# A change to a kernel

A Trainium2 kernel in Tile for eight cores. Each change is traced through the code before it is run; then its result is given, and at the end why.

## The inputs

From the reference program:

~~~python
kernel_name = 'mk_vit_tower_cls_d1_tok_img1024_r4_543267'
~~~

The reference program's inputs, by name, type and shape, before any split over the cores:

~~~text
x: bfloat16 [32, 3, 96, 96]
cls_tok: bfloat16 [1, 1, 256]
L0_tok_cls_token: bfloat16 [1, 1, 256]
L0_tok_cls_pos_embedding: bfloat16 [1, 1, 256]
L0_tok_ln1_g: bfloat16 [768]
L0_tok_ln1_b: bfloat16 [768]
L0_tok_W: bfloat16 [768, 256]
L0_tok_bias: bfloat16 [256]
L0_tok_ln2_g: bfloat16 [256]
L0_tok_ln2_b: bfloat16 [256]
L0_attn_W: bfloat16 [768, 256]
L0_attn_b: bfloat16 [768]
L0_ffn_centroids: bfloat16 [8, 256]
L0_ffn_ln_g: bfloat16 [8, 256]
L0_ffn_ln_b: bfloat16 [8, 256]
L0_ffn_w1: bfloat16 [8, 1024, 256]
L0_ffn_b1: bfloat16 [8, 1024]
L0_ffn_w2: bfloat16 [8, 256, 1024]
L0_ffn_b2: bfloat16 [8, 256]
~~~

## The kernel

This version passes the check below. Lines that stand in the diff are not repeated here, as marked.

~~~python
import numpy as np
import ml_dtypes
from concourse import mybir
import concourse.bass as bass
BF = mybir.dt.bfloat16
F32 = mybir.dt.float32
FR = mybir.dt.float32r
F16 = mybir.dt.float16
OP = mybir.AluOpType
ACTF = mybir.ActivationFunctionType
AX = mybir.AxisListType
G8 = [list(range(8))]
CORES = ("core_a", "core_b", "hbm")
EPS = 1e-5
CAP = 48
NB = CAP // 16
T = 38
def input_shard_spec():
    return {
        "x": (CORES, None, None, None),
        "L0_ffn_ln_g": (CORES, None),
        "L0_ffn_ln_b": (CORES, None),
        "L0_ffn_w1": (CORES, None, None),
        "L0_ffn_b1": (CORES, None),
        "L0_ffn_w2": (CORES, None, None),
        "L0_ffn_b2": (CORES, None),
# ... lines 27 to 38 stand in the diff
    valid = t_of < T
    for i in range(2):
        pe[64 * i + 2:64 * i + 38] = pe36
    nd = np.zeros((2, 128), np.float32)
    for b in range(2):
        nd[b] = valid & ((t_of >= 2) | ((b == 0) & (i_of == 0)))
    dup = lambda b, p: t_of[p] < 2 and not (b == 0 and i_of[p] == 0)
    L = np.zeros((3, 128, 128), np.float32)
    for li, (bs, bd) in enumerate(((0, 0), (0, 1), (1, 1))):
        for p in range(128):
            if not valid[p]:
                continue
            if dup(bd, p):
                if t_of[p] == 1 and bs == 0:
                    L[li, 0, p] = 1.0
                continue
            for q in range(128):
                if nd[bs, q] and (bs < bd or q < p):
                    L[li, q, p] = 1.0
# ... lines 58 to 68 stand in the diff
    patch = (t_of >= 2) & valid
    ind[0, 0:128] = patch
    ind[1, 128:256] = patch
# ... lines 72 to 83 stand in the diff
    ins = {k: v[(slice(None),) * len(v.shape)] for k, v in ins.items()}
    out = outs[0][:, :, :]
    cb_np, cf_np, io_np = _consts()
    cb_d = nc.inline_tensor(cb_np, name="cbf")
# ... lines 88 to 133 stand in the diff
        nc.sync.dma_start(out=io[:], in_=io_d[:, :])
# ... lines 135 to 202 stand in the diff
        WT = sb([128, 2, 768], BF, "WT")
        for c in range(2):
            wps = ps1([128, 768], BF, f"wps{c}")
# ... lines 206 to 224 stand in the diff
        cenc = sb([8, 256], F32, "cenc")
        V.tensor_scalar(cenc[:], cen[:], cenm[:], None, OP.subtract)
        cTp = ps1([128, 2, 8], F32, "cTp")
        for c in range(2):
# ... lines 229 to 415 stand in the diff
        for c in range(2):
            dp = ps1([128, 8 * CAP], F32, f"dp{c}")
            for b in range(2):
                PE.matmul(dp[:], lhsT=xn[b][:, c * 128:(c + 1) * 128], rhs=Pm[b][:], start=(b == 0), stop=(b == 1))
            dst = send[:, :, c * CAP:(c + 1) * CAP]
            src = dp[:].rearrange("p (e j) -> p e j", j=CAP)
            if c == 0:
                V.tensor_copy(dst, src)
            else:
                S.copy(dst, src)
        recv = sb([128, 8, FW], BF, "recv")
        with tc.collective(replica_groups=G8, shared_outs=[recv[:]], sems=1) as cc:
# ... lines 428 to 447 stand in the diff
            else:
                S.activation(hv, fp[:], ACTF.Relu, bias=fb1f[:, f:f + 1])
# ... lines 450 to 456 stand in the diff
                V.tensor_copy(ysend[:, k], yp[:])
            else:
                S.copy(ysend[:, k], yp[:])
        yr = sb([128, NB, 256], BF, "yr")
        with tc.collective(replica_groups=G8, shared_outs=[yr[:]], sems=1) as cc:
# ... lines 462 to 481 stand in the diff
~~~

## The check

Each version is built for the chip and then run in the instruction-level simulator with its race detector on. The run must end, and the outputs must be finite and agree with the reference within bounds. A version can fail by a data race, a semaphore race, a deadlock, NaN or inf, wrong values, a read of memory that it has not written, or a refusal by the build. The simulator fills memory that was never written with NaN and refuses most reads of bytes that still belong to an earlier tile. Tile gives a tile its slot at its first write; tiles of one tag take their slots in the order in which the code first writes them, while other ready work may be reordered; a deadlock over slots is found when the kernel is built.

## Change 1, to the kernel above

~~~diff
--- before.py
+++ after.py
@@ -27,12 +27,11 @@
     }
 def _consts():
     pos = np.arange(36)
-    wx, hy = pos // 6, pos % 6
+    hy, wx = pos // 6, pos % 6
     omega = (1.0 / np.float32(10000.0) ** (np.arange(64, dtype=np.float32) / np.float32(63))).astype(np.float32)
     xx = wx[:, None].astype(np.float32) * omega[None]
     yy = hy[:, None].astype(np.float32) * omega[None]
     pe36 = np.concatenate([np.sin(xx), np.cos(xx), np.sin(yy), np.cos(yy)], 1)
-    order = np.concatenate([[0, 1], 2 + hy * 6 + wx])
     pe = np.zeros((128, 256), np.float32)
     t_of = np.arange(128) % 64
     i_of = np.arange(128) // 64
@@ -58,11 +57,12 @@
     mask = np.zeros((128, T), np.float32)
     maskt = np.zeros((128, T), np.float32)
     delta = np.zeros((128, T), np.float32)
+    s_of = np.arange(T)
     for p in range(128):
         t = t_of[p]
         if t < T:
-            mask[p] = np.where(order[None, :] > order[t], -1e30, 0.0)
-            maskt[p] = np.where(order[t] > order[None, :], -1e30, 0.0)
+            mask[p] = np.where(s_of > t, -1e30, 0.0)
+            maskt[p] = np.where(t > s_of, -1e30, 0.0)
             delta[p, t] = 1.0
     bones = (i_of[:, None] == i_of[None, :]).astype(np.float32)
     ind = np.zeros((128, 256), np.float32)
@@ -72,12 +72,16 @@
     ind[2, 128:256] = t_of == 0
     ind[3, 128:256] = t_of == 1
     ind[4, 128:256] = t_of == 1
-    cb = np.concatenate([np.eye(128), L[0], L[1], L[2], bones, ind, mask, maskt, delta, nd[0][:, None], nd[1][:, None]], 1)
+    row0 = np.zeros((128, 256), np.float32)
+    row0[0, 0:128] = 1.0
+    row0[0, 128:256] = ~valid
+    e256 = np.tile(256.0 * np.arange(8), (128, 1))
+    cb = np.concatenate([np.eye(128), ind, row0, mask, maskt, delta, bones, L[0], L[1], L[2], nd[0][:, None], nd[1][:, None], e256], 1)
     kmask = np.zeros((128, 4), np.float32)
     for p in range(128):
         kmask[p, (p % 64) // 16] = 1.0
-    cf = np.concatenate([pe, kmask, nd.T, np.tile(8.0 - np.arange(8), (128, 1)), np.tile(CAP * np.arange(8.0), (128, 1)), np.eye(128)], 1)
-    io = np.tile(np.arange(8 * CAP), (128, 1))
+    cf = np.concatenate([pe, kmask, (nd.T - 1.0) * 1e4, np.tile(8.0 - np.arange(8), (128, 1)), np.eye(128)], 1)
+    io = np.tile((256 * np.arange(8)[:, None] + np.arange(CAP)[None]).reshape(-1), (128, 1))
     return cb.astype(ml_dtypes.bfloat16), cf.astype(np.float32), io.astype(np.float16)
 def kernel(tc, ins, outs):
     nc = tc.nc
@@ -88,46 +92,51 @@
     cf_d = nc.inline_tensor(cf_np, name="cf32")
     io_d = nc.inline_tensor(io_np, name="cio")
     V, S, P, PE = nc.vector, nc.scalar, nc.gpsimd, nc.tensor
-    with tc.sbuf_pool(name="sb", bufs=1) as pool, tc.psum_pool(name="ps", bufs=4) as pp:
+    with tc.sbuf_pool(name="sb", bufs=1) as pool, tc.psum_pool(name="ps", bufs=8) as pp:
         def sb(shape, dt, name):
             return pool.tile(shape, dt, name=name)
         def ps1(shape, dt, name):
             return pp.tile(shape, dt, name=name, tag="g")
-        def ps2(name):
-            return pp.tile([128, 2, 512], F32, name=name, tag="s2", bufs=2)
         xt = sb([72, 16, 96], BF, "xt")
         xw = sb([72, 6, 16, 16], BF, "xw")
         idb = sb([128, 128], BF, "idb")
         W = sb([128, 2, 3, 256], BF, "W")
         NCB = cb_np.shape[1]
-        cb = sb([128, NCB], BF, "cb")
+        cb = sb([128, NCB - 128], BF, "cb")
         cf = sb([128, cf_np.shape[1]], F32, "cf")
         io = sb([128, 8 * CAP], F16, "io")
         wq = sb([128, 6, 256], BF, "wq")
         w1 = sb([128, 8, 256], BF, "w1")
         w2 = sb([128, 2, 1024], BF, "w2")
-        g1 = sb([128, 2, 3], BF, "g1")
-        b1v = sb([128, 2, 3], BF, "b1v")
+        gb1 = sb([128, 2, 2, 3], BF, "gb1")
         vec5 = sb([5, 256], BF, "vec5")
-        rows = sb([1, 1280], BF, "rows")
+        rows = sb([128, 1280], BF, "rows")
         cen = sb([8, 256], BF, "cen")
         fgb = sb([128, 2, 2], BF, "fgb")
         fb1 = sb([128, 8], BF, "fb1")
+        zb = sb([128, 512], BF, "zb")
+        onesr = sb([128, 128], FR, "onesr")
+        xT = sb([128, 6, 4, 64], FR, "xT")
+        xsq = sb([128, 6, 4, 64], FR, "xsq")
+        gW = sb([128, 6, 258], FR, "gW")
+        V.memset(zb[:], 0.0)
+        V.memset(rows[:], 0.0)
+        S.dma_start(out=gb1[:, 0], in_=ins["L0_tok_ln1_g"].rearrange("(a q c) -> q a c", a=2, c=3))
         nc.sync.dma_start(out=xt[:], in_=ins["x"].rearrange("b c (h p) w -> (b c h) p w", p=16))
-        nc.scalar.dma_start(out=idb[:], in_=cb_d[:, 0:128])
+        nc.sync.dma_start(out=idb[:], in_=cb_d[:, 0:128])
         nc.sync.dma_start(out=W[:], in_=ins["L0_tok_W"].rearrange("(a q c) d -> q a c d", a=2, c=3))
-        nc.scalar.dma_start(out=g1[:], in_=ins["L0_tok_ln1_g"].rearrange("(a q c) -> q a c", a=2, c=3))
-        nc.scalar.dma_start(out=b1v[:], in_=ins["L0_tok_ln1_b"].rearrange("(a q c) -> q a c", a=2, c=3))
-        nc.sync.dma_start(out=cb[:], in_=cb_d[:, :])
+        S.dma_start(out=gb1[:, 1], in_=ins["L0_tok_ln1_b"].rearrange("(a q c) -> q a c", a=2, c=3))
+        S.preload_act_table_set("natural_log_exp_and_others")
+        nc.sync.dma_start(out=cb[:], in_=cb_d[:, 128:NCB])
+        nc.sync.dma_start(out=wq[:], in_=ins["L0_attn_W"].rearrange("(n p) c -> p n c", p=128))
         nc.sync.dma_start(out=cf[:], in_=cf_d[:, :])
-        nc.scalar.dma_start(out=rows[:, 0:256], in_=ins["L0_tok_bias"].unsqueeze(0))
-        nc.scalar.dma_start(out=vec5[0:1], in_=ins["L0_tok_ln2_g"].unsqueeze(0))
-        nc.scalar.dma_start(out=vec5[1:2], in_=ins["L0_tok_ln2_b"].unsqueeze(0))
-        nc.scalar.dma_start(out=vec5[2:3], in_=ins["cls_tok"][0])
-        nc.scalar.dma_start(out=vec5[3:4], in_=ins["L0_tok_cls_token"][0])
-        nc.scalar.dma_start(out=vec5[4:5], in_=ins["L0_tok_cls_pos_embedding"][0])
-        nc.sync.dma_start(out=wq[:], in_=ins["L0_attn_W"].rearrange("(n p) c -> p n c", p=128))
-        nc.sync.dma_start(out=rows[:, 256:1024], in_=ins["L0_attn_b"].unsqueeze(0))
+        P.dma_start(out=rows[0:1, 0:256], in_=ins["L0_tok_bias"].unsqueeze(0))
+        P.dma_start(out=vec5[0:1], in_=ins["L0_tok_ln2_g"].unsqueeze(0))
+        P.dma_start(out=vec5[1:2], in_=ins["L0_tok_ln2_b"].unsqueeze(0))
+        P.dma_start(out=vec5[2:3], in_=ins["cls_tok"][0])
+        P.dma_start(out=vec5[3:4], in_=ins["L0_tok_cls_token"][0])
+        P.dma_start(out=vec5[4:5], in_=ins["L0_tok_cls_pos_embedding"][0])
+        nc.sync.dma_start(out=rows[0:1, 256:1024], in_=ins["L0_attn_b"].unsqueeze(0))
         nc.sync.dma_start(out=cen[:], in_=ins["L0_ffn_centroids"])
         nc.sync.dma_start(out=w1[:], in_=ins["L0_ffn_w1"][0].rearrange("(n p) d -> p n d", p=128))
         nc.sync.dma_start(out=w2[:], in_=ins["L0_ffn_w2"][0].rearrange("(n p) f -> p n f", p=128))
@@ -135,68 +144,117 @@
         nc.sync.dma_start(out=fgb[:, 0, :], in_=ins["L0_ffn_ln_g"][0].rearrange("(n p) -> p n", p=128))
         nc.sync.dma_start(out=fgb[:, 1, :], in_=ins["L0_ffn_ln_b"][0].rearrange("(n p) -> p n", p=128))
         nc.sync.dma_start(out=fb1[:], in_=ins["L0_ffn_b1"][0].rearrange("(n p) -> p n", p=128))
-        nc.sync.dma_start(out=rows[:, 1024:1280], in_=ins["L0_ffn_b2"])
-        o = 128
-        Lm = [cb[:, o + 128 * k:o + 128 * (k + 1)] for k in range(3)]
-        o += 384
-        bones = cb[:, o:o + 128]; o += 128
-        ind = cb[0:5, o:o + 256]; o += 256
-        mask = cb[:, o:o + T]; o += T
-        maskt = cb[:, o:o + T]; o += T
-        delta = cb[:, o:o + T]; o += T
-        ndc = [cb[:, o:o + 1], cb[:, o + 1:o + 2]]
+        nc.sync.dma_start(out=rows[0:1, 1024:1280], in_=ins["L0_ffn_b2"])
+        o = 0
+        def cut(n):
+            nonlocal o
+            o += n
+            return cb[:, o - n:o]
+        ind = cut(256)[0:5]
+        e0 = cut(128)
+        inv0 = cut(128)
+        mask, maskt, delta = cut(T), cut(T), cut(T)
+        bones = cut(128)
+        Lm = [cut(128) for _ in range(3)]
+        ndc = [cut(1), cut(1)]
+        e256 = cut(8)
         pe = cf[:, 0:256]
         kmask = cf[:, 256:260]
-        ndf = cf[:, 260:262]
+        ndb = cf[:, 260:262]
         e8 = cf[:, 262:270]
-        ecap = cf[:, 270:278]
-        idf = cf[:, 278:406]
-        onesr = sb([128, 128], FR, "onesr")
-        P.memset(onesr[:].bitcast(F32), 1.0)
-        onesb = sb([1, 128], BF, "onesb")
-        P.memset(onesb[:], 1.0)
-        xT = sb([128, 6, 4, 64], FR, "xT")
-        xsq = sb([128, 6, 4, 64], FR, "xsq")
-        P.memset(xT[:].bitcast(F32), 0.0)
-        P.memset(xsq[:].bitcast(F32), 0.0)
-        gW = sb([128, 6, 258], FR, "gW")
-        P.memset(gW[:, :, 256:258].bitcast(F32), 1.0)
+        idf = cf[:, 270:398]
+        V.memset(xT[:].rearrange("p c b t -> p (c b) t")[:, :, 0:2].bitcast(F32), 0.0)
+        V.memset(xT[:].rearrange("p c b t -> p (c b) t")[:, :, 38:64].bitcast(F32), 0.0)
+        V.memset(xsq[:].rearrange("p c b t -> p (c b) t")[:, :, 0:2].bitcast(F32), 0.0)
+        V.memset(xsq[:].rearrange("p c b t -> p (c b) t")[:, :, 38:64].bitcast(F32), 0.0)
+        V.memset(onesr[:].bitcast(F32), 1.0)
+        V.memset(gW[:, :, 256:258].bitcast(F32), 1.0)
+        epst = sb([128, 2], F32, "epst")
+        V.memset(epst[:, 0:1], EPS)
+        V.memset(epst[:, 1:2], EPS * EPS)
         Vt = [sb([128, 16, 17], BF, f"Vt{b}") for b in range(2)]
-        att = [sb([128, 256], F32, f"att{b}") for b in range(2)]
+        pat = sb([128, 16, 17], BF, "pat")
+        P.memset(pat[:], 0.0)
+        P.memset(pat[0:1, :, 16:17], 1.0)
         for b in range(2):
             P.memset(Vt[b][:, :, 16:17], 1.0)
-            P.memset(att[b][:], 0.0)
-        xps = ps1([128, 6, 4, 36], BF, "xps")
+        def warm(n, name):
+            d = ps1([128, 512], F32, name)
+            for _ in range(n):
+                PE.matmul(d[:], lhsT=zb[:, 0:128], rhs=zb[:], start=True, stop=True)
+        warm(8, "warm0")
+        xps = [ps1([128, 3, 4, 36], F32, f"xps{a}") for a in range(2)]
         xtv = xt[:].rearrange("q p (w z) -> q w p z", w=6)
-        V.tensor_copy(xw[:, 0:4], xtv[:, 0:4])
-        S.copy(xw[:, 4:6], xtv[:, 4:6])
-        for w in range(6):
-            for a in range(2):
-                PE.transpose(xps[:, a * 3:a * 3 + 3, :, w * 6:w * 6 + 6].rearrange("p c b h -> p b c h"),
-                             xw[:, w, a * 8:a * 8 + 8].rearrange("q p z -> q (p z)"), idb[0:72, 0:72])
+        V.tensor_copy(xw[:, 0:3], xtv[:, 0:3])
+        V.tensor_copy(xw[:, 3:6], xtv[:, 3:6])
+        g1f = sb([128, 6], F32, "g1f")
+        Wv = W[:].rearrange("p a c d -> p (a c) d")
+        b1f = gb1[:, 1].rearrange("p a c -> p (a c)")
+        for a in range(2):
+            for w in range(6):
+                PE.matmul(xps[a][:, :, :, w::6].rearrange("p c b h -> p b c h"), lhsT=xw[:, w, a * 8:a * 8 + 8].rearrange("q p z -> q (p z)"),
+                          rhs=idb[0:72, 0:72], start=True, stop=True)
+            if a == 0:
+                V.tensor_copy(g1f[:], gb1[:, 0].rearrange("p a c -> p (a c)"))
         for k in range(2):
             sl = slice(3 * k, 3 * k + 3)
-            V.tensor_copy(xT[:, sl, :, 2:38], xps[:, sl])
-            S.activation(xsq[:, sl, :, 2:38], xps[:, sl], ACTF.Square)
-        g1f = sb([128, 6], F32, "g1f")
-        V.tensor_copy(g1f[:], g1[:].rearrange("p a c -> p (a c)"))
-        Wv = W[:].rearrange("p a c d -> p (a c) d")
-        for k in range(6):
+            V.tensor_copy(xT[:, sl, :, 2:38], xps[k][:])
+        for k in range(4):
+            S.activation(gW[:, k, 0:256], Wv[:, k], ACTF.Copy, scale=g1f[:, k:k + 1])
+        for k in range(4, 6):
             V.tensor_scalar(gW[:, k, 0:256], Wv[:, k], g1f[:, k:k + 1], None, OP.mult)
-        csp = ps1([128, 2, 256], F32, "csp")
-        for k in range(6):
-            PE.matmul(csp[:, 0], lhsT=onesr[:], rhs=gW[:, k, 0:256], start=(k == 0), stop=(k == 5))
+        for k in range(2):
+            sl = slice(3 * k, 3 * k + 3)
+            S.activation(xsq[:, sl, :, 2:38], xps[k][:], ACTF.Square)
         csb = sb([128, 2, 256], F32, "csb")
         cbp = ps1([128, 256], F32, "cbp")
-        b1f = b1v[:].rearrange("p a c -> p (a c)")
         for k in range(6):
             PE.matmul(cbp[:], lhsT=b1f[:, k:k + 1].broadcast_to([128, 128]), rhs=Wv[:, k], start=(k == 0), stop=False)
-        PE.matmul(cbp[:], lhsT=onesb[:], rhs=rows[:, 0:256], start=False, stop=True)
-        S.copy(csb[:, 0], csp[:, 0])
+        PE.matmul(cbp[:], lhsT=e0, rhs=rows[:, 0:256], start=False, stop=True)
         S.copy(csb[:, 1], cbp[:])
+        csp = ps1([128, 256], F32, "csp")
+        for k in range(6):
+            PE.matmul(csp[:], lhsT=onesr[:], rhs=gW[:, k, 0:256], start=(k == 0), stop=(k == 5))
+        S.copy(csb[:, 0], csp[:])
+        def rsq(dst, var, eps=None, scale=1.0, bias=0.0):
+            S.activation(dst, var, ACTF.Ln, bias=epst[:, 0:1] if eps is None else eps, scale=scale)
+            S.activation(dst, dst, ACTF.Exp, scale=-0.5, bias=bias)
+        def ln_stats(z, name):
+            st = sb([128, 6], F32, name + "st")
+            V.bn_stats(st[:], z)
+            mv = sb([128, 2], F32, name + "mv")
+            V.bn_aggr(mv[:], st[:])
+            return mv
+        R2 = range(2)
+        yps, qps = [], []
+        for b in R2:
+            yp_ = ps1([128, 258], F32, f"yps{b}")
+            for k in range(6):
+                PE.matmul(yp_[:], lhsT=xT[:, k, 2 * b:2 * b + 2].rearrange("p i t -> p (i t)"), rhs=gW[:, k], start=(k == 0), stop=(k == 5))
+            qp_ = ps1([128, 2], F32, f"qps{b}")
+            for k in range(6):
+                PE.matmul(qp_[:], lhsT=xsq[:, k, 2 * b:2 * b + 2].rearrange("p i t -> p (i t)"), rhs=onesr[:, 0:2], start=(k == 0), stop=(k == 5))
+            yps.append(yp_)
+            qps.append(qp_)
         gbp = ps1([128, 2, 256], F32, "gbp")
         PE.matmul(gbp[:, 0], lhsT=ind[:, 0:128], rhs=vec5[:], start=True, stop=True)
         PE.matmul(gbp[:, 1], lhsT=ind[:, 128:256], rhs=vec5[:], start=True, stop=True)
+        z = []
+        for b in R2:
+            nm = sb([128, 1], F32, f"nm{b}")
+            V.tensor_scalar(nm[:], yps[b][:, 256:257], -1.0 / 768, None, OP.mult)
+            msq = sb([128, 1], F32, f"msq{b}")
+            V.tensor_tensor(msq[:], nm[:], nm[:], OP.mult)
+            var = sb([128, 1], F32, f"var{b}")
+            V.scalar_tensor_tensor(var[:], qps[b][:, 0:1], 1.0 / 768, msq[:], OP.mult, OP.subtract)
+            V.tensor_scalar(var[:], var[:], 0.0, None, OP.max)
+            r1 = sb([128, 1], F32, f"r1{b}")
+            rsq(r1[:], var[:])
+            u = sb([128, 256], F32, f"u{b}")
+            V.scalar_tensor_tensor(u[:], csb[:, 0], nm[:], yps[b][:, 0:256], OP.mult, OP.add)
+            zb_ = sb([128, 256], F32, f"z{b}")
+            V.scalar_tensor_tensor(zb_[:], u[:], r1[:], csb[:, 1], OP.mult, OP.add)
+            z.append(zb_)
         GB = sb([128, 2, 256], F32, "GB")
         S.copy(GB[:, 0], gbp[:, 0])
         V.tensor_tensor(GB[:, 1], gbp[:, 1], pe, OP.add)
@@ -206,19 +264,90 @@
             for n in range(6):
                 PE.transpose(wps[:, n * 128:(n + 1) * 128], wq[:, n, c * 128:(c + 1) * 128], idb[:])
             S.copy(WT[:, c], wps[:])
+        drep = sb([128, T, 16], BF, "drep")
+        P.tensor_copy(drep[:], delta.unsqueeze(2).broadcast_to([128, T, 16]))
+        h = []
+        for b in R2:
+            mv = ln_stats(z[b][:], f"l2{b}")
+            r2 = sb([128, 1], F32, f"r2{b}")
+            rsq(r2[:], mv[:, 1:2])
+            w = sb([128, 256], F32, f"wg{b}")
+            V.scalar_tensor_tensor(w[:], z[b][:], mv[:, 0:1], GB[:, 0], OP.subtract, OP.mult)
+            hb = sb([128, 256], F32, f"h{b}")
+            V.scalar_tensor_tensor(hb[:], w[:], r2[:], GB[:, 1], OP.mult, OP.add)
+            h.append(hb)
+        xsT = []
+        for b in R2:
+            mv = ln_stats(h[b][:], f"la{b}")
+            ra = sb([128, 1], F32, f"ra{b}")
+            rsq(ra[:], mv[:, 1:2])
+            nra = sb([128, 1], F32, f"nra{b}")
+            V.scalar_tensor_tensor(nra[:], mv[:, 0:1], -1.0, ra[:], OP.mult, OP.mult)
+            xs0 = sb([128, 256], BF, f"xs0{b}")
+            S.activation(xs0[:], h[b][:], ACTF.Identity, scale=ra[:], bias=nra[:])
+            xp = ps1([128, 2, 128], BF, f"xp{b}")
+            for c in range(2):
+                PE.transpose(xp[:, c], xs0[:, c * 128:(c + 1) * 128], idb[:])
+            xsT_ = sb([128, 2, 128], BF, f"xsT{b}")
+            V.tensor_copy(xsT_[:], xp[:])
+            xsT.append(xsT_)
+        q, km = [], []
+        for b in R2:
+            kp = ps1([128, 2, 128], F32, f"kp{b}")
+            qp = ps1([128, 2, 128], F32, f"qp{b}")
+            for n in (2, 3, 0, 1):
+                dst = (qp if n < 2 else kp)[:, n % 2]
+                for c in range(2):
+                    PE.matmul(dst, lhsT=WT[:, c, n * 128:(n + 1) * 128], rhs=xsT[b][:, c], start=(c == 0), stop=False)
+                PE.matmul(dst, lhsT=rows[:, 256 + n * 128:256 + (n + 1) * 128], rhs=e0, start=False, stop=True)
+            q_ = sb([128, 2, 128], BF, f"q{b}")
+            km_ = sb([128, 4, 2, 128], BF, f"km{b}")
+            S.activation(km_[:, 0], kp[:], ACTF.Copy, scale=kmask[:, 0:1])
+            V.tensor_scalar(km_[:, 2], kp[:], kmask[:, 2:3], None, OP.mult)
+            S.activation(km_[:, 1], kp[:], ACTF.Copy, scale=kmask[:, 1:2])
+            V.tensor_scalar(km_[:, 3], kp[:], kmask[:, 3:4], None, OP.mult)
+            S.copy(q_[:], qp[:])
+            vp = ps1([128, 256], F32, f"vp{b}")
+            for c in range(2):
+                PE.matmul(vp[:], lhsT=xsT[b][:, c], rhs=WT[:, c, 512:768], start=(c == 0), stop=False)
+            PE.matmul(vp[:], lhsT=e0, rhs=rows[:, 768:1024], start=False, stop=True)
+            S.copy(Vt[b][:, :, 0:16], vp[:].rearrange("p (h d) -> p h d", d=16))
+            q.append(q_)
+            km.append(km_)
+        mrep = mask.unsqueeze(1).broadcast_to([128, 8, T])
+        mtrep = maskt.unsqueeze(1).broadcast_to([128, 8, T])
+        PT = [[None, None], [None, None]]
+        for b in R2:
+            for r in range(2):
+                rs = slice(64 * r, 64 * r + 64)
+                sps = ps1([128, 304], F32, f"sps{b}{r}")
+                PE.matmul(sps[:], lhsT=idb[:], rhs=mrep, start=True, stop=False, skip_group_check=True)
+                for hf in range(2):
+                    for i in range(2):
+                        os_ = slice(64 * i, 64 * i + 64)
+                        PE.matmul(sps[os_, hf * 152:hf * 152 + 152], lhsT=q[b][rs, hf, os_], rhs=km[b][rs, :, hf, 64 * i:64 * i + T],
+                                  start=False, stop=(hf == 1), skip_group_check=True)
+                negm = sb([128, 8], BF, f"negm{b}{r}")
+                V.tensor_reduce(negm[:], sps[:].rearrange("p (a s) -> p a s", s=T), AX.X, OP.max, negate=True)
+                stp = ps1([128, 304], F32, f"stp{b}{r}")
+                PE.matmul(stp[:], lhsT=idb[:], rhs=mtrep, start=True, stop=False, skip_group_check=True)
+                for hf in range(2):
+                    for i in range(2):
+                        os_ = slice(64 * i, 64 * i + 64)
+                        for v in range(4):
+                            PE.matmul(stp[os_, hf * 152 + v * T:hf * 152 + (v + 1) * T], lhsT=km[b][rs, v, hf, os_], rhs=q[b][rs, hf, 64 * i:64 * i + T],
+                                      start=False, stop=False, skip_group_check=True)
+                D = sb([128, T, 8], BF, f"D{b}{r}")
+                V.tensor_tensor(D[:], drep[:, :, 0:8], negm[:].unsqueeze(1).broadcast_to([128, T, 8]), OP.mult)
+                PE.matmul(stp[:], lhsT=bones, rhs=D[:].rearrange("p t a -> p a t"), start=False, stop=True, skip_group_check=True)
+                PT_ = sb([128, 8, T], BF, f"PT{b}{r}")
+                S.activation(PT_[:].rearrange("p a t -> p (a t)"), stp[:], ACTF.Exp, scale=0.25)
+                PT[b][r] = PT_
+        fgf = sb([128, 2, 2], F32, "fgf")
+        P.tensor_copy(fgf[:], fgb[:])
+        w1u = sb([128, 2, 1024], BF, "w1u")
         w1T = sb([128, 2, 1024], BF, "w1T")
-        for c in range(2):
-            wp1 = ps1([128, 1024], BF, f"w1p{c}")
-            for n in range(8):
-                PE.transpose(wp1[:, n * 128:(n + 1) * 128], w1[:, n, c * 128:(c + 1) * 128], idb[:])
-            S.copy(w1T[:, c], wp1[:])
         w2T = sb([128, 8, 256], BF, "w2T")
-        for h in range(2):
-            wp2 = ps1([128, 4, 256], BF, f"w2p{h}")
-            for n in range(4):
-                for c in range(2):
-                    PE.transpose(wp2[:, n, c * 128:(c + 1) * 128], w2[:, c, (h * 4 + n) * 128:(h * 4 + n + 1) * 128], idb[:])
-            S.copy(w2T[:, h * 4:h * 4 + 4], wp2[:])
         cenm = sb([8, 1], F32, "cenm")
         V.tensor_reduce(cenm[:], cen[:], AX.X, OP.add)
         V.tensor_scalar(cenm[:], cenm[:], 1.0 / 256, None, OP.mult)
@@ -229,187 +358,71 @@
             PE.transpose(cTp[:, c], cenc[:, c * 128:(c + 1) * 128], idf[0:8, 0:8])
         cT = sb([128, 2, 8], F32, "cT")
         V.tensor_copy(cT[:], cTp[:])
-        fgf = sb([128, 2, 2], F32, "fgf")
-        V.tensor_copy(fgf[:], fgb[:])
-        fb1f = sb([128, 8], F32, "fb1f")
-        V.tensor_copy(fb1f[:], fb1[:])
-        epst = sb([128, 1], F32, "epst")
-        P.memset(epst[:], EPS)
-        S.preload_act_table_set("natural_log_exp_and_others")
-        def rsq(dst, var):
-            S.activation(dst, var, ACTF.Ln, bias=epst[:])
-            S.activation(dst, dst, ACTF.Exp, scale=-0.5)
-        def rstd_of(var, name, mulv=None):
-            r = sb([128, 1], F32, name)
-            rsq(r[:], var)
-            return r
-        def ln_stats(z, name):
-            st = sb([128, 6], F32, name + "st")
-            V.bn_stats(st[:], z)
-            mv = sb([128, 2], F32, name + "mv")
-            V.bn_aggr(mv[:], st[:])
-            return mv
-        h = []
-        rawp = None
-        raws = sb([128, 2, 8], F32, "raws")
-        rstd3 = sb([128, 2], F32, "rstd3")
-        xn, base = [], []
-        for b in range(2):
-            yps = ps1([128, 258], F32, f"yps{b}")
-            qps = ps1([128, 2], F32, f"qps{b}")
-            for k in range(6):
-                PE.matmul(yps[:], lhsT=xT[:, k, 2 * b:2 * b + 2].rearrange("p i t -> p (i t)"), rhs=gW[:, k], start=(k == 0), stop=(k == 5))
-            for k in range(6):
-                PE.matmul(qps[:], lhsT=xsq[:, k, 2 * b:2 * b + 2].rearrange("p i t -> p (i t)"), rhs=onesr[:, 0:2], start=(k == 0), stop=(k == 5))
-            nm = sb([128, 1], F32, f"nm{b}")
-            V.tensor_scalar(nm[:], yps[:, 256:257], -1.0 / 768, None, OP.mult)
-            msq = sb([128, 1], F32, f"msq{b}")
-            V.tensor_tensor(msq[:], nm[:], nm[:], OP.mult)
-            var = sb([128, 1], F32, f"var{b}")
-            V.scalar_tensor_tensor(var[:], qps[:, 0:1], 1.0 / 768, msq[:], OP.mult, OP.subtract)
-            V.tensor_scalar(var[:], var[:], 0.0, None, OP.max)
-            r1 = rstd_of(var[:], f"r1{b}")
-            u = sb([128, 256], F32, f"u{b}")
-            V.scalar_tensor_tensor(u[:], csb[:, 0], nm[:], yps[:, 0:256], OP.mult, OP.add)
-            z = sb([128, 256], F32, f"z{b}")
-            V.scalar_tensor_tensor(z[:], u[:], r1[:], csb[:, 1], OP.mult, OP.add)
-            mv = ln_stats(z[:], f"l2{b}")
-            r2 = rstd_of(mv[:, 1:2], f"r2{b}")
-            w = sb([128, 256], F32, f"w{b}")
-            V.scalar_tensor_tensor(w[:], z[:], mv[:, 0:1], GB[:, 0], OP.subtract, OP.mult)
-            hb = sb([128, 256], F32, f"h{b}")
-            V.scalar_tensor_tensor(hb[:], w[:], r2[:], GB[:, 1], OP.mult, OP.add)
-            h.append(hb)
-            mv = ln_stats(hb[:], f"la{b}")
-            ra = rstd_of(mv[:, 1:2], f"ra{b}")
-            xs0 = sb([128, 256], BF, f"xs0{b}")
-            V.tensor_scalar(xs0[:], hb[:], mv[:, 0:1], ra[:], OP.subtract, OP.mult)
-            xp = ps1([128, 2, 128], BF, f"xp{b}")
-            for c in range(2):
-                PE.transpose(xp[:, c], xs0[:, c * 128:(c + 1) * 128], idb[:])
-            xsT = sb([128, 2, 128], BF, f"xsT{b}")
-            V.tensor_copy(xsT[:], xp[:])
-            qk = ps1([128, 4, 128], F32, f"qk{b}")
-            for n in range(4):
-                for c in range(2):
-                    PE.matmul(qk[:, n], lhsT=WT[:, c, n * 128:(n + 1) * 128], rhs=xsT[:, c], start=(c == 0), stop=False)
-                PE.matmul(qk[:, n], lhsT=rows[:, 256 + n * 128:256 + (n + 1) * 128], rhs=onesb[:], start=False, stop=True)
-            q = sb([128, 2, 128], BF, f"q{b}")
-            S.copy(q[:], qk[:, 0:2])
-            k_ = sb([128, 2, 128], BF, f"k{b}")
-            V.tensor_copy(k_[:], qk[:, 2:4])
-            km = sb([128, 4, 2, 128], BF, f"km{b}")
-            for v in range(4):
-                V.tensor_scalar(km[:, v], k_[:], kmask[:, v:v + 1], None, OP.mult)
-            vp = ps1([128, 256], F32, f"vp{b}")
-            for c in range(2):
-                PE.matmul(vp[:], lhsT=xsT[:, c], rhs=WT[:, c, 512:768], start=(c == 0), stop=False)
-            PE.matmul(vp[:], lhsT=onesb[:], rhs=rows[:, 768:1024], start=False, stop=True)
-            S.copy(Vt[b][:, :, 0:16], vp[:].rearrange("p (h d) -> p h d", d=16))
-            sps = ps2(f"sps{b}")
-            stp = ps2(f"stp{b}")
-            mrep = mask.unsqueeze(1).broadcast_to([128, 8, T])
-            mtrep = maskt.unsqueeze(1).broadcast_to([128, 8, T])
+        h1 = []
+        for b in R2:
+            op = ps1([128, 272], F32, f"op{b}")
+            PE.matmul(op[:], lhsT=inv0, rhs=pat[:].rearrange("p h d -> p (h d)"), start=True, stop=False, skip_group_check=True)
             for r in range(2):
-                PE.matmul(sps[:, r, 0:304], lhsT=idb[:], rhs=mrep, start=True, stop=False, skip_group_check=True)
-                PE.matmul(stp[:, r, 0:304], lhsT=idb[:], rhs=mtrep, start=True, stop=False, skip_group_check=True)
-            for r in range(2):
-                rs = slice(64 * r, 64 * r + 64)
-                for hf in range(2):
-                    for i in range(2):
-                        os_ = slice(64 * i, 64 * i + 64)
-                        PE.matmul(sps[os_, r, hf * 152:hf * 152 + 152], lhsT=q[rs, hf, os_], rhs=km[rs, :, hf, 64 * i:64 * i + T],
-                                  start=False, stop=(hf == 1), skip_group_check=True)
-                        for v in range(4):
-                            PE.matmul(stp[os_, r, hf * 152 + v * T:hf * 152 + (v + 1) * T], lhsT=km[rs, v, hf, os_], rhs=q[rs, hf, 64 * i:64 * i + T],
-                                      start=False, stop=False, skip_group_check=True)
-            negm = sb([128, 16], BF, f"negm{b}")
-            V.tensor_reduce(negm[:].rearrange("p (r a) -> p r a", r=2), sps[:, :, 0:304].rearrange("p r (a s) -> p r a s", s=T), AX.X, OP.max, negate=True)
-            D = sb([128, 16, T], BF, f"D{b}")
-            V.tensor_tensor(D[:], delta.unsqueeze(1).broadcast_to([128, 16, T]), negm[:].unsqueeze(2).broadcast_to([128, 16, T]), OP.mult)
-            for r in range(2):
-                PE.matmul(stp[:, r, 0:304], lhsT=bones, rhs=D[:, r * 8:r * 8 + 8], start=False, stop=True, skip_group_check=True)
-            PT = sb([128, 16, T], BF, f"PT{b}")
-            S.activation(PT[:].rearrange("p (r a) t -> p r (a t)", r=2), stp[:, :, 0:304], ACTF.Exp, scale=0.25)
-            op = ps2(f"op{b}")
-            for i in range(2):
-                ks = slice(64 * i, 64 * i + T)
-                for hh in range(16):
-                    r, rem = divmod(hh, 8)
-                    hf, v = divmod(rem, 4)
-                    hd = hf * 8 + r * 4 + v
-                    PE.matmul(op[ks, i, hd * 17:hd * 17 + 17], lhsT=PT[ks, hh], rhs=Vt[b][ks, hd], start=True, stop=True)
-                oi = op[ks, i, 0:272].rearrange("p (h d) -> p h d", d=17)
-                rc = sb([128, 16], F32, f"rc{b}{i}")
-                V.reciprocal(rc[ks], oi[:, :, 16])
-                V.tensor_tensor(att[b][ks].rearrange("p (h d) -> p h d", d=16), oi[:, :, 0:16], rc[ks].unsqueeze(2).broadcast_to([T, 16, 16]), OP.mult)
-            h1 = sb([128, 256], F32, f"h1{b}")
-            V.tensor_tensor(h1[:], hb[:], att[b][:], OP.add)
+                for i in range(2):
+                    ks = slice(64 * i, 64 * i + T)
+                    for rem in range(8):
+                        hf, v = divmod(rem, 4)
+                        hd = hf * 8 + r * 4 + v
+                        PE.matmul(op[ks, hd * 17:hd * 17 + 17], lhsT=PT[b][r][ks, rem], rhs=Vt[b][ks, hd], start=False, stop=True, skip_group_check=True)
+            oi = op[:].rearrange("p (h d) -> p h d", d=17)
+            rc = sb([128, 16], F32, f"rc{b}")
+            V.reciprocal(rc[:], oi[:, :, 16])
+            att = sb([128, 256], F32, f"att{b}")
+            V.tensor_tensor(att[:].rearrange("p (h d) -> p h d", d=16), oi[:, :, 0:16], rc[:].unsqueeze(2).broadcast_to([128, 16, 16]), OP.mult)
+            h1_ = sb([128, 256], F32, f"h1{b}")
+            V.tensor_tensor(h1_[:], h[b][:], att[:], OP.add)
+            h1.append(h1_)
+        xn, base, oh, Pm, mvs, mxs, slots = [], [], [], [], [], [], []
+        mx = sb([128, 2], F32, "mx")
+        lv = sb([128, 2, 2], F32, "lv")
+        s2 = sb([128, 2], F32, "s2")
+        slot = sb([128, 2], F32, "slot")
+        for b in R2:
             hp = ps1([128, 2, 128], F32, f"hp{b}")
             for c in range(2):
-                PE.transpose(hp[:, c], h1[:, c * 128:(c + 1) * 128], idf)
+                PE.transpose(hp[:, c], h1[b][:, c * 128:(c + 1) * 128], idf)
             hT = sb([128, 2, 128], F32, f"hT{b}")
             S.copy(hT[:], hp[:])
             rawp = ps1([128, 8], F32, f"rawp{b}")
             for c in range(2):
                 PE.matmul(rawp[:], lhsT=hT[:, c], rhs=cT[:, c], start=(c == 0), stop=(c == 1))
-            V.tensor_copy(raws[:, b], rawp[:])
-            mv = ln_stats(h1[:], f"lf{b}")
-            rsq(rstd3[:, b:b + 1], mv[:, 1:2])
-            xs = sb([128, 256], F32, f"xs{b}")
-            V.tensor_scalar(xs[:], h1[:], mv[:, 0:1], rstd3[:, b:b + 1], OP.subtract, OP.mult)
-            vv = sb([128, 1], F32, f"vv{b}")
-            V.tensor_tensor(vv[:], rstd3[:, b:b + 1], rstd3[:, b:b + 1], OP.mult)
-            V.tensor_tensor(vv[:], vv[:], mv[:, 1:2], OP.mult)
-            rx = rstd_of(vv[:], f"rx{b}")
-            xnb = sb([128, 256], BF, f"xn{b}")
-            V.tensor_scalar(xnb[:], xs[:], rx[:], ndf[:, b:b + 1], OP.mult, OP.mult)
-            xn.append(xnb)
-            bs = sb([128, 256], F32, f"base{b}")
-            P.tensor_tensor(bs[:], h1[:], xs[:], OP.add)
-            base.append(bs)
-        B8 = [128, 2, 8]
-        mx = sb([128, 2], F32, "mx")
-        V.tensor_reduce(mx[:], raws[:], AX.X, OP.max)
-        ge = sb(B8, F32, "ge")
-        V.tensor_tensor(ge[:], raws[:], mx[:].unsqueeze(2).broadcast_to(B8), OP.is_ge)
-        V.tensor_tensor(ge[:], ge[:], e8.unsqueeze(1).broadcast_to(B8), OP.mult)
-        m2 = sb([128, 2], F32, "m2")
-        V.tensor_reduce(m2[:], ge[:], AX.X, OP.max)
-        oh = sb(B8, BF, "oh")
-        V.tensor_tensor(oh[:], ge[:], m2[:].unsqueeze(2).broadcast_to(B8), OP.is_equal)
-        alpha = sb([128, 2], F32, "alpha")
-        V.tensor_tensor(alpha[:], mx[:], rstd3[:], OP.mult)
-        V.tensor_scalar(alpha[:], alpha[:], -80.0, None, OP.max)
-        S.activation(alpha[:], alpha[:], ACTF.Exp, scale=-1.0)
-        V.tensor_scalar(alpha[:], alpha[:], 1.0, None, OP.add)
-        V.reciprocal(alpha[:], alpha[:])
-        posp = ps1([128, 3, 8], F32, "posp")
-        PE.matmul(posp[:, 0], lhsT=Lm[0], rhs=oh[:, 0], start=True, stop=True)
-        PE.matmul(posp[:, 1], lhsT=Lm[1], rhs=oh[:, 0], start=True, stop=False)
-        PE.matmul(posp[:, 1], lhsT=Lm[2], rhs=oh[:, 1], start=False, stop=True)
-        PE.matmul(posp[:, 2], lhsT=ndc[0].broadcast_to([128, 128]), rhs=oh[:, 0], start=True, stop=False)
-        PE.matmul(posp[:, 2], lhsT=ndc[1].broadcast_to([128, 128]), rhs=oh[:, 1], start=False, stop=True)
-        t1 = sb(B8, F32, "t1")
-        V.tensor_tensor(t1[:], oh[:], posp[:, 0:2], OP.mult)
-        pa = sb([128, 2], F32, "pa")
-        V.tensor_reduce(pa[:], t1[:], AX.X, OP.add)
-        t2 = sb(B8, F32, "t2")
-        V.tensor_tensor(t2[:], oh[:], ecap.unsqueeze(1).broadcast_to(B8), OP.mult)
-        pb = sb([128, 2], F32, "pb")
-        V.tensor_reduce(pb[:], t2[:], AX.X, OP.add)
-        V.tensor_tensor(pb[:], pb[:], pa[:], OP.add)
-        ov = sb([128, 2], F32, "ov")
-        V.tensor_scalar(ov[:], pa[:], float(CAP), 10000.0, OP.is_ge, OP.mult)
-        slot = sb([128, 2], F32, "slot")
-        V.tensor_tensor(slot[:], pb[:], ov[:], OP.add)
-        cmx = sb([128, 1], F32, "cmx")
-        V.tensor_reduce(cmx[:], posp[:, 2], AX.X, OP.max)
-        Pm = []
-        for b in range(2):
+            st = sb([128, 6], F32, f"lfst{b}")
+            V.bn_stats(st[:], h1[b][:])
+            V.bn_aggr(lv[:, b], st[:])
+            V.tensor_reduce(mx[:, b:b + 1], rawp[:], AX.X, OP.max)
+            ge = sb([128, 8], F32, f"ge{b}")
+            V.scalar_tensor_tensor(ge[:], rawp[:], mx[:, b:b + 1], e8, OP.is_ge, OP.mult)
+            m2 = sb([128, 1], F32, f"m2{b}")
+            V.tensor_reduce(m2[:], ge[:], AX.X, OP.max)
+            oh_ = sb([128, 8], BF, f"oh{b}")
+            V.tensor_scalar(oh_[:], ge[:], m2[:], None, OP.is_equal)
+            oh.append(oh_)
+            posp = ps1([128, 8], F32, f"posp{b}")
+            PE.matmul(posp[:], lhsT=idb[:], rhs=e256, start=True, stop=False)
+            if b == 1:
+                PE.matmul(posp[:], lhsT=Lm[1], rhs=oh[0][:], start=False, stop=False)
+            PE.matmul(posp[:], lhsT=Lm[2 * b], rhs=oh_[:], start=False, stop=True)
+            t1 = sb([128, 8], F32, f"t1{b}")
+            V.tensor_tensor_reduce(out=t1[:], in0=oh_[:], in1=posp[:], scale=1.0, scalar=0.0, op0=OP.mult, op1=OP.add, accum_out=slot[:, b:b + 1])
             pm = sb([128, 8 * CAP], BF, f"Pm{b}")
             V.tensor_scalar(pm[:], io[:], slot[:, b:b + 1], None, OP.is_equal)
             Pm.append(pm)
+            rsq(s2[:, b:b + 1], lv[:, b, 1:2], eps=epst[:, 1:2], scale=1.0 + EPS, bias=ndb[:, b:b + 1])
+            ns2 = sb([128, 1], F32, f"ns2{b}")
+            V.scalar_tensor_tensor(ns2[:], lv[:, b, 0:1], -1.0, s2[:, b:b + 1], OP.mult, OP.mult)
+            xnb = sb([128, 256], BF, f"xn{b}")
+            S.activation(xnb[:], h1[b][:], ACTF.Identity, scale=s2[:, b:b + 1], bias=ns2[:])
+            xn.append(xnb)
+        cntp = ps1([128, 8], F32, "cntp")
+        PE.matmul(cntp[:], lhsT=ndc[0].broadcast_to([128, 128]), rhs=oh[0][:], start=True, stop=False)
+        PE.matmul(cntp[:], lhsT=ndc[1].broadcast_to([128, 128]), rhs=oh[1][:], start=False, stop=True)
+        cmx = sb([128, 1], F32, "cmx")
+        V.tensor_reduce(cmx[:], cntp[:], AX.X, OP.max)
         FW = 2 * CAP + 2
         send = sb([128, 8, FW], BF, "send")
         V.tensor_copy(send[:, :, 2 * CAP:FW].rearrange("p s f -> p s f"), cmx[:].unsqueeze(2).broadcast_to([128, 8, 2]))
@@ -428,20 +441,50 @@
             (rsem,) = cc.sems
             n = cc.remote_dma_broadcast_einops(recv[:], send[:], remote_sem=rsem, rearrange="R p S f -> S p R f")
             cc.wait_inc(rsem, n, acquire=[recv[:]])
+        for c in range(2):
+            wp1 = ps1([128, 1024], BF, f"w1p{c}")
+            for n in range(8):
+                PE.transpose(wp1[:, n * 128:(n + 1) * 128], w1[:, n, c * 128:(c + 1) * 128], idb[:])
+            S.copy(w1u[:, c], wp1[:])
+            P.tensor_scalar(w1T[:, c], w1u[:, c], fgf[:, 0, c:c + 1], None, OP.mult)
+        for hh in range(2):
+            wp2 = ps1([128, 4, 256], BF, f"w2p{hh}")
+            for n in range(4):
+                for c in range(2):
+                    PE.transpose(wp2[:, n, c * 128:(c + 1) * 128], w2[:, c, (hh * 4 + n) * 128:(hh * 4 + n + 1) * 128], idb[:])
+            S.copy(w2T[:, hh * 4:hh * 4 + 4], wp2[:])
+        b1p = ps1([128, 8], F32, "b1p")
+        for f in range(8):
+            for c in range(2):
+                PE.matmul(b1p[:, f:f + 1], lhsT=w1u[:, c, f * 128:(f + 1) * 128], rhs=fgb[:, 1, c:c + 1], start=(c == 0), stop=(c == 1))
+        fb1f = sb([128, 8], F32, "fb1f")
+        V.tensor_tensor(fb1f[:], b1p[:], fb1[:], OP.add)
+        r3 = sb([128, 2], F32, "r3")
+        rsq(r3[:], lv[:, :, 1])
+        alpha = sb([128, 2], F32, "alpha")
+        V.tensor_tensor(alpha[:], mx[:], r3[:], OP.mult)
+        V.tensor_scalar(alpha[:], alpha[:], -80.0, None, OP.max)
+        S.activation(alpha[:], alpha[:], ACTF.Exp, scale=-1.0)
+        V.tensor_scalar(alpha[:], alpha[:], 1.0, None, OP.add)
+        V.reciprocal(alpha[:], alpha[:])
+        nr3 = sb([128, 2], F32, "nr3")
+        V.scalar_tensor_tensor(nr3[:], lv[:, :, 0], -1.0, r3[:], OP.mult, OP.mult)
+        V.tensor_scalar(r3[:], r3[:], 1.0, None, OP.add)
+        for b in R2:
+            bs = sb([128, 256], F32, f"base{b}")
+            S.activation(bs[:], h1[b][:], ACTF.Identity, scale=r3[:, b:b + 1], bias=nr3[:, b:b + 1])
+            base.append(bs)
         ptp = ps1([128, 2, NB, 128], BF, "ptp")
         for b in range(2):
             for k in range(NB):
                 PE.transpose(ptp[:, b, k], Pm[b][:].rearrange("p (q k) -> p k q", k=NB)[:, k], idb[:])
         PmT = sb([128, 2, NB, 128], BF, "PmT")
         S.copy(PmT[:], ptp[:])
-        hn = sb([128, 2, 8, CAP], BF, "hn")
-        for c in range(2):
-            V.tensor_scalar(hn[:, c], recv[:, :, c * CAP:(c + 1) * CAP], fgf[:, 0, c:c + 1], fgf[:, 1, c:c + 1], OP.mult, OP.add)
         hid = sb([128, 8, 8, CAP], BF, "hid")
         for f in range(8):
             fp = ps1([128, 8 * CAP], F32, f"fp{f}")
             for c in range(2):
-                PE.matmul(fp[:], lhsT=w1T[:, c, f * 128:(f + 1) * 128], rhs=hn[:, c], start=(c == 0), stop=(c == 1))
+                PE.matmul(fp[:], lhsT=w1T[:, c, f * 128:(f + 1) * 128], rhs=recv[:, :, c * CAP:(c + 1) * CAP], start=(c == 0), stop=(c == 1))
             hv = hid[:, f].rearrange("p r j -> p (r j)")
             if f % 2 == 0:
                 V.tensor_scalar(hv, fp[:], fb1f[:, f:f + 1], 0.0, OP.add, OP.max)
@@ -450,7 +493,7 @@
         ysend = sb([128, NB, 256], BF, "ysend")
         for k in range(NB):
             yp = ps1([128, 256], F32, f"yp{k}")
-            PE.matmul(yp[:], lhsT=onesb[:], rhs=rows[:, 1024:1280], start=True, stop=False)
+            PE.matmul(yp[:], lhsT=e0, rhs=rows[:, 1024:1280], start=True, stop=False)
             for f in range(8):
                 PE.matmul(yp[:], lhsT=hid[:, f].rearrange("p r j -> p (r j)").rearrange("p (q k) -> p k q", k=NB)[:, k], rhs=w2T[:, f], start=False, stop=(f == 7))
             if k % 2 == 0:
@@ -462,20 +505,17 @@
             (rsem,) = cc.sems
             n = cc.remote_dma_broadcast_einops(yr[:], ysend[:], remote_sem=rsem, rearrange="R (S a) k d -> S (R a) k d")
             cc.wait_inc(rsem, n, acquire=[yr[:]])
-        mine = sb([128, 2, 256], BF, "mine")
+        ov_ = out.rearrange("(r b i) t d -> b i t r d", i=2, b=2)
         for b in range(2):
             fo = ps1([128, 256], F32, f"fo{b}")
             for k in range(NB):
                 PE.matmul(fo[:], lhsT=PmT[:, b, k], rhs=yr[:, k], start=(k == 0), stop=(k == NB - 1))
-            V.scalar_tensor_tensor(mine[:, b], fo[:], alpha[:, b:b + 1], base[b][:], OP.mult, OP.add)
-        fin = sb([128, 8, 2, 256], BF, "fin")
-        with tc.collective(replica_groups=G8, shared_outs=[fin[:]], sems=1) as cc:
-            (rsem,) = cc.sems
-            n = cc.remote_dma_broadcast_einops(fin[:].rearrange("p r b d -> p r (b d)"), mine[:].rearrange("p b d -> p (b d)"), remote_sem=rsem, repeat="R p f -> S p R f")
-            cc.wait_inc(rsem, n, acquire=[fin[:]])
-        fv = fin[:].rearrange("p r b d -> p (r b) d")
-        ov_ = out.rearrange("(n i) t d -> i t n d", i=2)
-        for i in range(2):
-            nc.sync.dma_start(out=ov_[i, 0:2], in_=fv[64 * i:64 * i + 2])
-            for w in range(6):
-                nc.sync.dma_start(out=ov_[i, 2:38].rearrange("(h w) n d -> w h n d", w=6)[w], in_=fv[64 * i + 2 + w * 6:64 * i + 8 + w * 6])
+            mine = sb([128, 256], BF, f"mine{b}")
+            V.scalar_tensor_tensor(mine[:], fo[:], alpha[:, b:b + 1], base[b][:], OP.mult, OP.add)
+            fin = sb([128, 8, 256], BF, f"fin{b}")
+            with tc.collective(replica_groups=G8, shared_outs=[fin[:]], sems=1) as cc:
+                (rsem,) = cc.sems
+                n = cc.remote_dma_broadcast_einops(fin[:], mine[:], remote_sem=rsem, repeat="R p f -> S p R f")
+                cc.wait_inc(rsem, n, acquire=[fin[:]])
+            for i in range(2):
+                nc.sync.dma_start(out=ov_[b, i], in_=fin[64 * i:64 * i + T])
~~~

### Trace

**1. Hunks in order.**
- `_consts`: patch order becomes row-major, `order` goes, `row0` and `e256` are added, and `cb`, `cf`, `io` are repacked.
- Pools: tag "g" has 8 banks and `s2` goes. `rows` becomes [128,1280], and `gb1`, `zb`, `pat` are new. Loads change queues.
- Tokenizer: matmuls into F32 `xps[a]` replace transposes. `gW`, `csp`, `cbp` are reordered.
- Attention: phases run per b; `sps`, `stp`, `D`, `PT` are per (b, r). `op` becomes one bank with an `inv0` seed.
- Routing: per-b `posp` through `e256`, a fused `slot`, and `s2`/`ns2` for `xn`.
- FFN: w1/w2 transposes move behind the first exchange, and the layer-norm gain and bias fold into `w1T`/`fb1f`.
- Output: two collectives, `fin0` and `fin1`, each with direct stores.

**2. Constant offsets.** After the identity, `cb` holds ind 256, row0 256, mask/maskt/delta 114, bones 128, L 384, nd 2, e256 8: 1148 columns. The `cut` calls take 256, 128, 128, 38×3, 128, 128×3, 1, 1, 8, also 1148, in the same order. `cf` is 256+4+2+8+128 = 398, matching `idf = cf[:, 270:398]`.

**3. Token order.** Position 0 lands at column 0, position 7 at h=1, w=1, position 35 at 5·6+5. `xps[a][:, :, :, w::6]` writes column 6h+w, and `hy, wx = pos // 6, pos % 6` gives the same coordinates. The old `order` was 2+hy·6+wx, now the stored index itself, so `s_of > t` is the old causal test. The 72 moving columns are (b c h), as in the output view. Do repeated starts in one bank destroy data? A start clears bits, not data, and no xps group accumulates.

**4. Unwritten memory.** `rows` is zeroed before row 0 is loaded, so K=128 matmuls with `e0` read zeros elsewhere and return row 0. `xT` and `xsq` get columns 0:2 and 38:64 by memset and 2:38 by copy or Square. `gW` columns 256:258 are set to one. `Vt` column 16 is set and 0:16 copied. All five rows of `vec5` are loaded. Every first read has a writer.

**5. PSUM slots.** First writes run warm0, xps0, xps1, cbp, csp, yps0, qps0, yps1: eight. qps1 then needs warm0, which has no reader. gbp needs xps0, whose readers are the xT copy and the Square, both upstream. wps0 needs xps1, likewise. Later, kp, qp and vp per b are drained before much follows; `stp` waits only on `sps` through `negm` and `D`. Does any tile wait on one first written eight or more later? None does. Sizes: xps 1728 bytes, gbp 2048, w1p 2048, sps 1216, op 1088; each fits one bank.

**6. Scores.** For r=0, `sps` is seeded with the mask over 304 columns and all partitions, setting its bits. The four products then add into rows 0–63 or 64–127. `stp` works the same way, and `bones` with D as "p t a -> p a t" adds the negated maximum of query t. `D` is delta[p,t]·negm[p,a], the old product in another layout. Each bank sees only one 64-row half r, besides full-height matmuls.

**7. The merged `op` bank.** The seed gives zero for valid rows and 1 in column 16 for invalid rows, because `pat[0:1, :, 16:17]` is 1 and `inv0` row 0 is `~valid`. Reciprocals there are of 1. The products add into bits already set: i=0 at partitions 0–37, i=1 at 64–101. The old code gave each i its own bank. Now two row tiles, keys at 0 and at 64, write one bank.

Is that a collision? The Trainium skill reports the vendor's warning that different row tiles must not access one bank at the same time, while the error it reports measuring for two row tiles is for one bank × quadrant. Here i=0 occupies quadrants 0–1 and i=1 quadrants 2–3, so no quadrant or byte is shared. The narrower condition is not met; the vendor's wording leaves a residual risk.

**8. Routing.** `posp` is 256e plus the count, and `slot` selects it through `oh`. `io` has 256e+j with maximum 1792+47 = 1839, exact in fp16; 256e is exact in bf16. Counts stay at most 152, so overflow past 48 cannot reach the next 256. Invalid tokens select slot 256e, but `ndb` of −1e4 makes `s2` zero, so their `xn` is zero. The double normalisation is 1/sqrt(v(1+e)+e²), which is `scale=1.0 + EPS` with bias EPS². With variance 0, Ln sees about 1e-10, finite.

**9. FFN.** recv·(g·w1) + w1·b replaces (recv·g+b)·w1. `b1p` uses the unscaled `w1u`, and each column's two matmuls finish before the next start. GpSimd reads `w1u` in SBUF, not PSUM. `alpha` and `nr3` read `r3` before one is added; h1·(1+r3) − mean·r3 equals the old base.

**10. Operands.** `ge` and `slot` each have one PSUM input. The pages do not spell out `tensor_tensor_reduce` or Copy with a pointer scale; no printed line contradicts their operands.

**11. Output.** Image index r·4+b·2+i equals the old (n i) with n = 2r+b. `ov_[b, i]` and `fin[64 * i:64 * i + T]` are both [38,8,256]. Each collective has its own `fin{b}`, semaphore and wait before the stores.

**12. Weighing.** No certain fault appears. The riskiest new access is the shared `op` bank; `ks = slice(64 * i, 64 * i + T)` keeps the halves in separate quadrants. Less likely is a refusal of a new instruction form. The forecast is a pass.

Verdict before the run: it passes the check (chance of passing: 70 in 100).

### Result

The version passed the check.

## Why change 1 passed

A near version deadlocked:

~~~text
concourse.bass_interp.DeadlockException: Deadlock detected!
Tile w1_316 (needed by I-317, InstTensorScalarPtr from kernel.py::275) is waiting for a slot of tag 'w1' (without tag= or offset=, a tile's tag is its name) of pool 'sb' (bufs=1); all of that tag's slots are held by w1_108.
If the tiles on a line above must be live at the same time, raise bufs= for their tag or give some of them another tag.
Core 0, ins I-319, InstTensorScalarPtr from kernel.py::277 deadlocked waiting for instruction I-317, InstTensorScalarPtr from kernel.py::275 to complete in instruction I-319
[cut]
~~~

From that version to this one:

~~~diff
--- before.py
+++ after.py
@@ -184,5 +184,5 @@
                 PE.matmul(d[:], lhsT=zb[:, 0:128], rhs=zb[:], start=True, stop=True)
         warm(8, "warm0")
-        xps = ps1([128, 6, 4, 36], BF, "xps")
+        xps = [ps1([128, 3, 4, 36], F32, f"xps{a}") for a in range(2)]
         xtv = xt[:].rearrange("q p (w z) -> q w p z", w=6)
         V.tensor_copy(xw[:, 0:3], xtv[:, 0:3])
@@ -193,11 +193,11 @@
         for a in range(2):
             for w in range(6):
-                PE.transpose(xps[:, a * 3:a * 3 + 3, :, w::6].rearrange("p c b h -> p b c h"),
-                             xw[:, w, a * 8:a * 8 + 8].rearrange("q p z -> q (p z)"), idb[0:72, 0:72])
+                PE.matmul(xps[a][:, :, :, w::6].rearrange("p c b h -> p b c h"), lhsT=xw[:, w, a * 8:a * 8 + 8].rearrange("q p z -> q (p z)"),
+                          rhs=idb[0:72, 0:72], start=True, stop=True)
             if a == 0:
                 V.tensor_copy(g1f[:], gb1[:, 0].rearrange("p a c -> p (a c)"))
         for k in range(2):
             sl = slice(3 * k, 3 * k + 3)
-            V.tensor_copy(xT[:, sl, :, 2:38], xps[:, sl])
+            V.tensor_copy(xT[:, sl, :, 2:38], xps[k][:])
         for k in range(4):
             S.activation(gW[:, k, 0:256], Wv[:, k], ACTF.Copy, scale=g1f[:, k:k + 1])
@@ -206,5 +206,5 @@
         for k in range(2):
             sl = slice(3 * k, 3 * k + 3)
-            S.activation(xsq[:, sl, :, 2:38], xps[:, sl], ACTF.Square)
+            S.activation(xsq[:, sl, :, 2:38], xps[k][:], ACTF.Square)
         csb = sb([128, 2, 256], F32, "csb")
         cbp = ps1([128, 256], F32, "cbp")
@@ -272,5 +272,5 @@
             r2 = sb([128, 1], F32, f"r2{b}")
             rsq(r2[:], mv[:, 1:2])
-            w = sb([128, 256], F32, f"w{b}")
+            w = sb([128, 256], F32, f"wg{b}")
             V.scalar_tensor_tensor(w[:], z[b][:], mv[:, 0:1], GB[:, 0], OP.subtract, OP.mult)
             hb = sb([128, 256], F32, f"h{b}")
~~~

The place where this version could most easily have broken is slot naming. Pool `sb` has `bufs=1`, and a tile without a tag takes its name as its tag, so two different live tiles must not share a name. `w1 = sb([128, 8, 256], BF, "w1")` holds the FFN weight, which the change leaves live until the transposes behind the first exchange. The layer-norm temporary is made in a loop over b with a built name; the line that keeps it right is `w = sb([128, 256], F32, f"wg{b}")`, giving `wg0` and `wg1`.

The near version had `f"w{b}"` there. At b=1 that is `w1`. Its message says tile `w1_316` waits for a slot of tag 'w1' whose only slot is held by `w1_108`, which can only be the weight tile, since no other tile of the pool is named `w1`. The weight's last readers, the transposes into `w1p0` and `w1p1`, now stand in the code after attention and the exchange. They read no result of those, but they write PSUM tiles of tag "g", which are first written in code order, so they must follow `xp1` and the later tiles that need `h` from that very temporary, and the slot could never be freed. In the kernel before the change the same name `f"w{b}"` stood, but the w1 transposes were written ahead of the layer norm and read only loaded tiles, so the slot came free first.

The xps edits also differ between the two versions; the message does not name them.

The trace in hindsight. The forecast was right, but the risk that the near version exposes was not examined: no step checks SBUF names under `bufs=1`, although step 1 records that the w1/w2 transposes "move behind the first exchange".

Step 5, "Does any tile wait on one first written eight or more later? None does", counted only PSUM tag "g"; its first eight (warm0, xps0, xps1, cbp, csp, yps0, qps0, yps1) recount correctly. The offsets 1148 and 398 and the maximum slot 1839 also recount.

The pass settles, for the build and the simulator only, the doubt in step 7 over the shared `op` bank and in step 10 over operand forms; the first rested on the vendor's wording, the second on no printed rule. On a chip the two row tiles in one bank are not run.

To carry over. When a change delays the last reader of a tile in a `bufs=1` pool, expand every f-string tile name and check that none equals that tile's name while it is live, especially for a tile on which that last reader depends.
